# A change to a kernel

A Trainium2 kernel in raw Bass. Each change is traced through the code before it is run; then its result is given, and at the end why.

## The inputs

From the reference program:

~~~python
kernel_name = 'mk_gnn_resnorm_d1_gnn_r8_a0a5e6'
~~~

The reference program's inputs, by name, type and shape:

~~~text
x: float32 [6250, 128]
src: int32 [206250]
dst: int32 [206250]
L0_gnn_W_enc: float32 [128, 128]
L0_gnn_b_enc: float32 [128]
L0_gnn_Wm1: float32 [2, 128, 256]
L0_gnn_bm1: float32 [2, 128]
L0_gnn_Wm2: float32 [2, 128, 128]
L0_gnn_bm2: float32 [2, 128]
L0_gnn_Wu: float32 [2, 128, 256]
L0_gnn_bu: float32 [2, 128]
L0_gnn_gamma: float32 [2, 128]
L0_gnn_beta: float32 [2, 128]
L0_gnn_W_out: float32 [128, 128]
L0_gnn_b_out: float32 [128]
~~~

## The kernel

This version passes the check below. Parts that the changes do not touch are left out, as marked.

~~~python
import numpy as np
FEAT = 128
TILE = 128
TPG = 4
# ... lines 5 to 11 stand in the diff
LEAD = 2
LAYERS = 2
EPS = 1e-5
# ... lines 15 to 24 stand in the diff
    from contextlib import ExitStack
# ... lines 26 to 32 stand in the diff
    with ctx:
        def sb(name, shape, dt=fp32):
            return ctx.enter_context(nc.sbuf_tensor(name, shape, dt))
        def sem(name):
            return ctx.enter_context(nc.semaphore(name))
        a_table = [nc.dram_tensor(f"a_table{l}", (NPAD, FEAT), fp32, kind="Internal").ap() for l in range(LAYERS)]
        b_table = [nc.dram_tensor(f"b_table{l}", (NPAD, PARTS * FEAT), bf16, kind="Internal").ap() for l in range(LAYERS)]
        base_dram = nc.dram_tensor("base_dram", (128, PER_ROW), fp32, kind="Internal").ap()
        xT = sb("xT", [FEAT, NPAD])
        hT = sb("hT", [FEAT, NPAD])
        acc = sb("acc", [FEAT, NPAD])
        degree = sb("degree", [1, NPAD])
# ... lines 45 to 49 left out
        w_enc = sb("w_enc", [FEAT, FEAT])
        w_out = sb("w_out", [FEAT, FEAT])
        w_m1 = sb("w_m1", [FEAT, LAYERS, 2 * FEAT])
        w_m2 = sb("w_m2", [FEAT, LAYERS, FEAT])
        w_uh = sb("w_uh", [FEAT, LAYERS, FEAT])
        w_ua = sb("w_ua", [FEAT, LAYERS, FEAT])
        cols = sb("cols", [FEAT, 2 + 3 * LAYERS])
        bm2_row = sb("bm2_row", [1, LAYERS, FEAT])
        bm1_all = sb("bm1_all", [128, LAYERS, FEAT])
# ... lines 59 to 66 left out
        averager = sb("averager", [128, 128])
        eps_col = sb("eps_col", [128, 1])
        zeros = sb("zeros", [FEAT, CHUNK])
# ... lines 70 to 77 left out
        src_ix = sb("src_ix", [TILE, SLOTS, TPG], i32)
        rows = sb("rows", [TILE, SLOTS, GROUP])
        window = sb("window", [WIN, SLOTS, PARTS * FEAT], bf16)
        onehot = sb("onehot", [TILE, 2, GROUP])
        spread = sb("spread", [WIN, 2, GROUP], bf16)
# ... lines 83 to 93 stand in the diff
        sq = sb("sq", [FEAT, CHUNK])
        std = sb("std", [FEAT, CHUNK])
        rstd = sb("rstd", [FEAT, CHUNK])
        y_out = sb("y_out", [FEAT, CHUNK])
# ... lines 98 to 101 left out
        dst_gf = flat_rows[:, RUN:2 * RUN]
# ... lines 103 to 113 stand in the diff
        iotas_made = sem("iotas_made")
# ... lines 115 to 125 left out
        enc_ready = sem("enc_ready")
        agg_ready = sem("agg_ready")
        agg_copied = sem("agg_copied")
        upd_ready = sem("upd_ready")
        u_ready = sem("u_ready")
        mean_ready = sem("mean_ready")
        dev_ready = sem("dev_ready")
        sq_ready = sem("sq_ready")
        var_ready = sem("var_ready")
        std_ready = sem("std_ready")
        rstd_ready = sem("rstd_ready")
        norm_ready = sem("norm_ready")
        h_ready = sem("h_ready")
        h_kept = sem("h_kept")
        table_ready = sem("table_ready")
        a_staged = sem("a_staged")
        b_full_ready = sem("b_full_ready")
        b_hi_ready = sem("b_hi_ready")
        b_rest_ready = sem("b_rest_ready")
        b_mid_ready = sem("b_mid_ready")
# ... lines 146 to 152 stand in the diff
        proj_ready = sem("proj_ready")
        out_ready = sem("out_ready")
        y_stored = sem("y_stored")
        src_ready = [sem(f"src_ready{k}") for k in range(2)]
        rows_ready = [sem(f"rows_ready{k}") for k in range(SLOTS)]
        window_ready = [sem(f"window_ready{k}") for k in range(SLOTS)]
# ... lines 159 to 162 left out
        pre_ready = sem("pre_ready")
# ... lines 164 to 178 left out
        g_added = sem("g_added")
# ... lines 180 to 195 stand in the diff
                with eng.Fori(0, plain) as b:
                    body(b, BLOCK, None)
            if BESIDE:
                with eng.Fori(LEAD, LEAD + BESIDE) as b:
# ... lines 200 to 212 stand in the diff
            return b * (BLOCK // SLOTS) + i // SLOTS + 1 + layer * -(-(GROUPS - i % SLOTS) // SLOTS)
        def half_fills(layer, b, i):
            first = i % SLOTS // HALF * HALF
            return b * (BLOCK // SLOTS) + i // SLOTS + 1 + layer * -(-(GROUPS - first) // SLOTS)
        def load_starts(engine, b, i, n):
            _, starts = nc.values_load_multi_w_load_instructions(
# ... lines 219 to 233 stand in the diff
            sp.dma_start(xT[:, :], d["xT"]).then_inc(x_in, 16)
            for name, buf in zip(WEIGHTS, (w_enc, w_m1, cols, w_out, w_m2, w_uh, w_ua, bm2_row, floor)):
                view = buf[:, :, :] if len(buf.shape) == 3 else buf[:, :]
                sp.dma_start(view, d[name]).then_inc(inputs_in, 16)
            sp.dma_start(bm1_all[:, :, :], d["bm1"].rearrange("(o l) f -> o l f", o=1).broadcast_to([128, LAYERS, FEAT])
                         ).then_inc(inputs_in, 16)
            sp.dma_start(dst_i[:, :], d["dst_tiles"]).then_inc(dst_in, 16)
            sp.wait_ge(base_found, 1)
            sp.dma_start(base_dram, base[:, :]).then_inc(base_stored, 16)
# ... lines 243 to 262 stand in the diff
                        g, slot = b * BLOCK + i + layer * GROUPS, i % SLOTS
                        if slot == 0:
                            starts = load_starts(mybir.EngineType.SP, b, i, n)
                        if slot % HALF == 0:
                            m = min(HALF, n - i)
                            sp.wait_ge(pre_ready, g + m)
                            sp.nop(nofuse=True)
# ... lines 270 to 280 stand in the diff
                    sp.nop(nofuse=True)
                    sp.dma_start(src_ix[:, 0, :], d["src_tiles"][:, bass.ds(g * TPG, TPG)]).then_inc(g_src_ready, 16)
                    with sp.Fori(0, WINDOWS) as w:
                        sp.wait_ge(g_added, n * WINDOWS + w + 1)
                        sp.nop(nofuse=True)
                        sp.dma_start(window[:, 0, :], b_table[layer][bass.ds(w * WIN, WIN), :]).then_inc(g_window_ready, 16)
            sp.wait_ge(flag_ready, 1)
# ... lines 288 to 295 stand in the diff
                    all_windows(layer)
            sp.wait_ge(y_stored, CHUNKS * 16)
        @block.gpsimd
        def _(pool):
            pool.iota(iota_i[:, :], pattern=[[1, 128]], base=0, channel_multiplier=0).then_inc(iotas_made, 1)
            pool.iota(part_i[:, :], pattern=[[0, 1]], base=0, channel_multiplier=1).then_inc(iotas_made, 1)
# ... lines 302 to 311 stand in the diff
                pool.indirect_dma_start(
                    out=rows[:, slot, t * FEAT:(t + 1) * FEAT], out_offset=None, in_=a_table[layer][:, :],
                    in_offset=bass.IndirectOffsetOnAxis(ap=src_ix[:, slot, t:t + 1], axis=0)).then_inc(done, 16)
            def few_windows(layer):
                def body(b, n, c):
                    for i in range(n):
                        slot = i % SLOTS
                        if slot % HALF == 0:
                            pool.wait_ge(src_ready[slot // HALF], half_fills(layer, b, i) * 16)
                            pool.nop(nofuse=True)
                        pool.wait_ge(pre_ready, b * BLOCK + i + layer * GROUPS + 1)
                        pool.nop(nofuse=True)
                        for t in range(TPG):
                            gather(layer, slot, t, rows_ready[slot])
                in_blocks(pool, body)
            def all_windows(layer):
                with pool.Fori(0, GROUPS) as g:
                    pool.wait_ge(g_src_ready, (g + layer * GROUPS + 1) * 16)
# ... lines 330 to 332 left out
            for layer in range(LAYERS):
# ... lines 334 to 341 stand in the diff
                    few_windows(layer)
                with pool.Else():
# ... lines 344 to 407 stand in the diff
                    last = nc.tensor.transpose(flipped[:, q, at], onehot[:, q, at], ident[:, :])
# ... lines 409 to 428 left out
            def few_windows(layer):
                def flip_group(g, q):
                    pe.wait_ge(onehot_ready, g + SLOTS + 1)
                    pe.wait_ge(spread_ready, g + SLOTS - 1)
                    flip(q, flipped_ready)
                def body(b, n, c):
                    for i in range(n):
                        g, q = b * BLOCK + i + layer * GROUPS, i % 2
                        pe.wait_ge(spread_ready, g + SLOTS + 1)
                        pe.wait_ge(window_ready[i % SLOTS], fills(layer, b, i) * 16)
                        pe.wait_ge(pre_ready, g + SLOTS - 1)
                        pick(i % SLOTS, q, picked_ready)
                        if not is_last(b, i):
                            flip_group(g + 1, 1 - q)
# ... lines 443 to 449 stand in the diff
                        sum_up(q, summed_ready)
# ... lines 451 to 457 stand in the diff
                        n = (g + layer * GROUPS) * WINDOWS + w
# ... lines 459 to 463 left out
                        pe.wait_ge(g_msg_ready, n + 1)
# ... lines 465 to 471 stand in the diff
                with pe.Else():
# ... lines 473 to 547 stand in the diff
                def spread_group(g, q):
                    act.wait_ge(flipped_ready, g + SLOTS + 1)
                    act.wait_ge(picked_ready, g + SLOTS - 1)
                    nc.scalar.activation(spread[:, q, :], flipped[:, q, :], ACT.Copy).then_inc(spread_ready, 1)
                def body(b, n, c):
                    for i in range(n):
                        g, q = b * BLOCK + i + layer * GROUPS, i % 2
                        act.wait_ge(pre_ready, g + SLOTS + 1)
                        act.wait_ge(summed_ready, g + SLOTS - 1)
                        nc.scalar.activation(msg[:, q, :], pre[:, q, :], ACT.Relu).then_inc(msg_ready, 1)
# ... lines 558 to 567 stand in the diff
                        n = (g + layer * GROUPS) * WINDOWS + w
                        act.wait_ge(g_flipped_ready, n + 1)
# ... lines 570 to 576 stand in the diff
                with act.Else():
                    all_windows(layer)
        @block.vector
        def _(dve):
# ... lines 581 to 584 left out
                dve.wait_ge(dve_step, steps[0])
# ... lines 586 to 593 stand in the diff
            nc.vector.memset(eps_col[:, :], EPS)
            nc.vector.memset(zeros[:, :], 0.0)
# ... lines 596 to 608 left out
            dve.wait_ge(inputs_in, LOADS)
            nc.vector.tensor_tensor(unfit[:, 1, :], floor[:, :], base[:, :], ALU.is_gt)
# ... lines 611 to 637 stand in the diff
            nc.vector.tensor_copy(base_row[:, :], base_all[0:1, :]).then_inc(rows_of_base, 1)
            dve.wait_ge(rows_of_base, 1)
            link(nc.vector.tensor_copy(dst_f[:, :], dst_i[:, :]))
            nc.vector.tensor_tensor(rel[:, :].rearrange("p (g t) -> p g t", t=TPG),
                                    dst_f[:, :].rearrange("p (g t) -> p g t", t=TPG),
                                    base_all[:, 0:GROUPS].rearrange("p (g o) -> p g o", o=1).broadcast_to([128, GROUPS, TPG]),
# ... lines 644 to 687 stand in the diff
                    iota[:, :].rearrange("p (o n) -> p o n", o=1).broadcast_to([TILE, TPG, WIN]),
                    rel_cols.rearrange("p (t o) -> p t o", o=1).broadcast_to([TILE, TPG, WIN]), ALU.is_equal)
# ... lines 690 to 695 left out
            def few_windows(layer):
                def onehot_group(g_in_layer, q):
                    dve.wait_ge(summed_ready, g_in_layer + layer * GROUPS + SLOTS - 1)
                    one_hots(rel[:, bass.ds(g_in_layer * TPG, TPG)], q).then_inc(onehot_ready, 1)
                def body(b, n, c):
                    for i in range(n):
                        g, q, slot = b * BLOCK + i + layer * GROUPS, i % 2, i % SLOTS
                        if slot == 0:
                            starts = load_starts(mybir.EngineType.DVE, b, i, n)
                        if not is_last(b, i):
                            onehot_group(b * BLOCK + i + 1, 1 - q)
                        dve.wait_ge(rows_ready[slot], fills(layer, b, i) * (16 * TPG))
                        dve.wait_ge(picked_ready, g + SLOTS + 1)
                        dve.wait_ge(msg_ready, g + SLOTS - 1)
# ... lines 710 to 716 stand in the diff
                onehot_group(0, 0)
# ... lines 718 to 724 stand in the diff
                        n = (g + layer * GROUPS) * WINDOWS + w
                        nc.vector.tensor_scalar(rel_win[:, :], dst_f[:, bass.ds(g * TPG, TPG)],
                                                win_start[:, bass.ds(w, 1)], None, ALU.subtract).then_inc(g_rel_ready, 1)
                        dve.wait_ge(g_rel_ready, n + 1)
                        one_hots(rel_win[:, :], 0).then_inc(g_onehot_ready, 1)
                        dve.wait_ge(g_rows_ready, (g + layer * GROUPS + 1) * (16 * TPG))
# ... lines 731 to 734 left out
# ... lines 735 to 741 stand in the diff
                with dve.Else():
                    all_windows(layer)
def kernel(**inputs):
# ... lines 745 to 747 left out
# ... lines 748 to 754 stand in the diff
        return _np.ascontiguousarray(_np.swapaxes(w, 0, 1))
    xT = _np.zeros((FEAT, npad), a["x"].dtype)
    xT[:, :nodes] = a["x"].T
    src = _np.zeros(groups * GROUP, a["src"].dtype)
# ... lines 759 to 765 stand in the diff
    arrays = {
        "xT": xT,
# ... lines 768 to 783 left out
    d["yT"] = nc.dram_tensor("yT", (FEAT, npad), _mybir.dt.float32, kind="ExternalOutput").ap()
# ... lines 785 to 787 left out
~~~

## The check

Each version is built for the chip and then run in the instruction-level simulator with its race detector on. The run must end, and the outputs must be finite and agree with the reference within bounds. A version can fail by a data race, a semaphore race, a deadlock, NaN or inf, wrong values, a read of memory that it has not written, or a refusal by the build. The simulator fills memory that was never written with NaN and refuses most reads of bytes that still belong to an earlier tile.

## Change 1, to the kernel above

~~~diff
--- before.py
+++ after.py
@@ -5,7 +5,7 @@
 GROUP = TILE * TPG
 WIN = 128
 CHUNK = 256
-SUB = CHUNK // 128
+WIDE = 512
 SLOTS = 8
 HALF = SLOTS // 2
 BLOCK = 2 * SLOTS
@@ -15,10 +15,12 @@
 NO_NODE = 1 << 20
 def sizes(nodes, edges):
     groups = -(-edges // GROUP)
-    chunks = -(-nodes // CHUNK)
+    npad = -(-nodes // WIN) * WIN
+    chunks = -(-npad // CHUNK)
     blocks = (groups - 1) // BLOCK
-    beside = max(0, min(blocks - LEAD, chunks))
-    return groups, chunks, chunks * CHUNK, -(-groups // 128), -(-nodes // WIN), blocks, beside
+    beside = max(0, min(blocks - LEAD, chunks - 1))
+    tail = int(beside == blocks - LEAD and 0 < beside < chunks - 1)
+    return groups, npad, -(-groups // 128), chunks, -(-npad // WIDE), blocks, beside, tail
 def build(nc, d, nodes, edges):
     import concourse.bass as bass
     from concourse import mybir
@@ -26,7 +28,8 @@
     fp32, bf16, i32 = mybir.dt.float32, mybir.dt.bfloat16, mybir.dt.int32
     ALU, ACT = mybir.AluOpType, mybir.ActivationFunctionType
     AX = mybir.AxisListType
-    GROUPS, CHUNKS, NPAD, PER_ROW, WINDOWS, BLOCKS, BESIDE = sizes(nodes, edges)
+    GROUPS, NPAD, PER_ROW, CHUNKS, WIDES, BLOCKS, BESIDE, TAIL = sizes(nodes, edges)
+    WINDOWS = NPAD // WIN
     PARTS = 3
     TOP = NPAD - WIN
     ctx = ExitStack()
@@ -83,11 +86,11 @@
         pre = sb("pre", [TILE, 2, GROUP])
         msg = sb("msg", [TILE, 2, GROUP])
         rel_win = sb("rel_win", [TILE, TPG])
-        h_new = sb("h_new", [FEAT, 2, CHUNK])
-        a_stage = sb("a_stage", [128, 2, CHUNK])
-        b_stage = sb("b_stage", [128, 2, SUB, PARTS, FEAT], bf16)
-        b_full = sb("b_full", [128, CHUNK])
-        b_rest = sb("b_rest", [128, CHUNK])
+        h_new = sb("h_new", [FEAT, 2, WIDE])
+        a_stage = sb("a_stage", [128, 2, WIDE // 128, FEAT])
+        b_stage = sb("b_stage", [128, 2, WIDE // 128, PARTS, FEAT], bf16)
+        b_full = sb("b_full", [128, 2, WIDE // 128, FEAT])
+        b_rest = sb("b_rest", [128, 2, WIDE // 128, FEAT])
         agg_s = sb("agg_s", [FEAT, CHUNK])
         u_s = sb("u_s", [FEAT, CHUNK])
         dev = sb("dev", [FEAT, CHUNK])
@@ -103,11 +106,11 @@
         dst_gv = flat_rows[:, 0:RUN]
         ps = ctx.enter_context(nc.psum_tensor("ps", [128, 8, 512], fp32))
         flipped, picked, summed_ps = ps[:, 0:2, :], ps[:, 2:4, :], ps[:, 4:6, :]
-        by_sub = lambda bank: ps[:, bank, 0:CHUNK].rearrange("p (k f) -> p k f", k=SUB)
-        enc_ps = [ps[:, q, 0:CHUNK] for q in range(2)]
-        a0_ps, b0_ps = [by_sub(2), by_sub(3)], [by_sub(4), by_sub(5)]
+        by_part = lambda bank: ps[:, bank, :].rearrange("p (k f) -> p k f", f=FEAT)
+        enc_ps = [ps[:, q, :] for q in range(2)]
+        a0_ps, b0_ps = [by_part(2), by_part(3)], [by_part(4), by_part(5)]
         agg_ps, upd_ps, mean_ps, var_ps = (ps[:, 6 + k % 2, 0:CHUNK] for k in range(4))
-        a1_ps, b1_ps = by_sub(6), by_sub(7)
+        a1_ps, b1_ps = by_part(6), by_part(7)
         inputs_in = sem("inputs_in")
         x_in = sem("x_in")
         dst_in = sem("dst_in")
@@ -146,7 +149,6 @@
         b_staged = sem("b_staged")
         a0_stored = [sem(f"a0_stored{q}") for q in range(2)]
         b0_stored = [sem(f"b0_stored{q}") for q in range(2)]
-        tables_stored = sem("tables_stored")
         a1_stored = sem("a1_stored")
         b1_stored = sem("b1_stored")
         acc_cleared = sem("acc_cleared")
@@ -180,16 +182,22 @@
         WEIGHTS = ("w_enc", "w_m1", "cols", "w_out", "w_m2", "w_uh", "w_ua", "bm2_row", "floor")
         LOADS = 16 * (len(WEIGHTS) + 1)
         block = ctx.enter_context(nc.Block())
-        def in_chunks(eng, body):
-            pairs = (CHUNKS - 1) // 2
-            if pairs:
-                with eng.Fori(0, pairs) as i:
+        def in_wides(eng, body):
+            pairs = max(1, (WIDES - 2) // 2)
+            for c in range(min(2, WIDES)):
+                body(c, c, 0, width(c))
+            if pairs > 1:
+                with eng.Fori(1, pairs) as i:
                     for q in range(2):
-                        body(i * 2 + q, q)
-            for c in range(2 * pairs, CHUNKS):
-                body(c, c % 2)
-        def is_last_chunk(c):
-            return isinstance(c, int) and c == CHUNKS - 1
+                        body(i * 2 + q, q, i, WIDE)
+            for c in range(2 * pairs, WIDES):
+                body(c, c % 2, c // 2, width(c))
+        def width(c):
+            return NPAD - c * WIDE if isinstance(c, int) and c == WIDES - 1 else WIDE
+        def is_last_wide(c):
+            return isinstance(c, int) and c == WIDES - 1
+        def early(c):
+            return isinstance(c, int) and c < 2
         def in_blocks(eng, body):
             plain = min(LEAD, BLOCKS)
             if plain:
@@ -200,13 +208,17 @@
                     body(b, BLOCK, b - LEAD)
             for b in range(plain + BESIDE, BLOCKS):
                 body(b, BLOCK, None)
-            body(BLOCKS, GROUPS - BLOCKS * BLOCK, None)
-        def in_rest(eng, first, body):
-            if CHUNKS - first > 1:
-                with eng.Fori(first, CHUNKS) as c:
-                    body(c)
-            elif CHUNKS - first == 1:
-                body(first)
+            body(BLOCKS, GROUPS - BLOCKS * BLOCK, BESIDE if TAIL else None)
+        def steps_beside(i, n):
+            return range(i * BLOCK // n, (i + 1) * BLOCK // n)
+        def in_rest(eng, first, step, layer):
+            def body(c, w):
+                for k in range(BLOCK):
+                    step(layer, c, k, w)
+            if CHUNKS - 1 > first:
+                with eng.Fori(first, CHUNKS - 1) as c:
+                    body(c, CHUNK)
+            body(CHUNKS - 1, NPAD - (CHUNKS - 1) * CHUNK)
         def is_last(b, i):
             return isinstance(b, int) and b * BLOCK + i == GROUPS - 1
         def fills(layer, b, i):
@@ -219,15 +231,18 @@
                 base_row[0:1, bass.ds(b * BLOCK + i, min(SLOTS, n - i))], engines=[engine], min_val=0, max_val=TOP,
                 skip_runtime_bounds_check_because="the starts were clamped to 0..TOP where they were found")
             return starts
-        def chunk(buf, c):
-            return buf[:, bass.ds(c * CHUNK, CHUNK)]
+        def chunk(buf, c, w):
+            return buf[:, bass.ds(c * CHUNK, w)]
+        def wide(buf, c, w):
+            return buf[:, bass.ds(c * WIDE, w)]
         def norms(layer, c, again):
             return c if layer == 0 else CHUNKS + c * 2 + again
-        def all_steps(step, layer):
-            def body(c):
-                for k in range(BLOCK):
-                    step(layer, c, k)
-            return body
+        def by_node(table, start, w):
+            return table[bass.ds(start, w), :].rearrange("(k p) f -> p k f", p=128)
+        def a_rows(q, w):
+            return a_stage[:, q, 0:w // 128, :]
+        def b_rows(q, w):
+            return b_stage[:, q, 0:w // 128, :, :].rearrange("p k t f -> p k (t f)")
         @block.sync
         def _(sp):
             sp.dma_start(dst_g, d["dst_groups"]).then_inc(dst_in, 16)
@@ -243,20 +258,18 @@
             sp.wait_ge(base_stored, 16)
             sp.dma_start(base_all[:, :], base_dram.rearrange("(o p) k -> o (p k)", o=1).broadcast_to([128, 128 * PER_ROW])
                          ).then_inc(base_spread, 16)
-            def store_tables(c, q):
-                to = bass.ds(c * CHUNK, CHUNK)
+            def store_tables(c, q, r, w):
                 sp.wait_ge(a_staged, c + 1)
                 sp.nop(nofuse=True)
-                sp.dma_start(a_table[0][to, :].rearrange("(k p) f -> p k f", p=128),
-                             a_stage[:, q, :].rearrange("p (k f) -> p k f", k=SUB)).then_inc(a0_stored[q], 16)
-                sp.wait_ge(b_staged, c + 1 + 2)
-                sp.dma_start(b_table[0][to, :].rearrange("(k p) f -> p k f", p=128),
-                             b_stage[:, q, :, :, :].rearrange("p k t f -> p k (t f)")).then_inc(b0_stored[q], 16)
-                used = (c - q) // 2 + 1
-                sp.wait_ge(a0_stored[q], used * 16)
-                sp.wait_ge(b0_stored[q], used * 16)
-                sp.sem_inc(tables_stored, 1)
-            in_chunks(sp, store_tables)
+                sp.dma_start(by_node(a_table[0], c * WIDE, w), a_rows(q, w)).then_inc(a0_stored[q], 16)
+                if not early(c) or c == 1:
+                    store_b(c - 1, 1 - q, WIDE)
+            def store_b(c, q, w):
+                sp.wait_ge(b_staged, c + 1)
+                sp.nop(nofuse=True)
+                sp.dma_start(by_node(b_table[0], c * WIDE, w), b_rows(q, w)).then_inc(b0_stored[q], 16)
+            in_wides(sp, store_tables)
+            store_b(WIDES - 1, (WIDES - 1) % 2, width(WIDES - 1))
             def few_windows(layer):
                 def body(b, n, c):
                     for i in range(n):
@@ -270,11 +283,20 @@
                             sp.dma_start(src_ix[:, slot:slot + m, :].rearrange("p s t -> p (s t)"),
                                          d["src_tiles"][:, bass.ds((b * BLOCK + i) * TPG, m * TPG)]
                                          ).then_inc(src_ready[slot // HALF], 16)
+                        if i == 0:
+                            for q in range(2) if layer == 0 else ():
+                                sp.wait_ge(b0_stored[q], 16 * ((WIDES + 1 - q) // 2))
+                            if layer:
+                                sp.wait_ge(b1_stored, CHUNKS * 16)
                         sp.wait_ge(picked_ready, g + 1)
                         sp.dma_start(window[:, slot, :], b_table[layer][bass.ds(starts[slot], WIN), :]
                                      ).then_inc(window_ready[slot], 16)
                 in_blocks(sp, body)
             def all_windows(layer):
+                for q in range(2) if layer == 0 else ():
+                    sp.wait_ge(b0_stored[q], 16 * ((WIDES + 1 - q) // 2))
+                if layer:
+                    sp.wait_ge(b1_stored, CHUNKS * 16)
                 with sp.Fori(0, GROUPS) as g:
                     n = g + layer * GROUPS
                     sp.wait_ge(g_added, n * WINDOWS + 1)
@@ -288,8 +310,6 @@
             many = sp.value_load(flag[0:1, 0:1], min_val=0, max_val=1)
             sp.wait_ge(rows_of_base, 1)
             for layer in range(LAYERS):
-                if layer:
-                    sp.wait_ge(b1_stored, CHUNKS * 16)
                 with sp.If(many == 0):
                     few_windows(layer)
                 with sp.Else():
@@ -302,10 +322,6 @@
             pool.iota(win_i[:, :], pattern=[[WIN, WINDOWS]], base=0, channel_multiplier=0).then_inc(iotas_made, 1)
             pool.memset(acc[:, :], 0.0).then_inc(cleared, 1)
             pool.memset(degree[:, :], 0.0).then_inc(cleared, 1)
-            def keep(c, q):
-                pool.wait_ge(h_ready, c + 1)
-                pool.tensor_copy(chunk(hT, c), h_new[:, q, :]).then_inc(h_kept, 1)
-            in_chunks(pool, keep)
             pool.wait_ge(flag_ready, 1)
             many = pool.value_load(flag[0:1, 0:1], min_val=0, max_val=1)
             def gather(layer, slot, t, done):
@@ -334,8 +350,9 @@
                 if layer:
                     pool.wait_ge(a1_stored, CHUNKS * 16)
                 else:
-                    pool.wait_ge(tables_stored, CHUNKS + 2)
-                    pool.nop(nofuse=True)
+                    for q in range(2):
+                        pool.wait_ge(a0_stored[q], 16 * ((WIDES + 1 - q) // 2))
+                        pool.nop(nofuse=True)
                     pool.wait_ge(unfit_found, 1)
                 pool.nop(nofuse=True)
                 with pool.If(many == 0):
@@ -344,64 +361,69 @@
                     all_windows(layer)
         @block.tensor
         def _(pe):
-            def tables(layer, h, a_out, b_out):
+            def tables(layer, h, w, a_out, b_out):
                 for out, of in ((a_out, 0), (b_out, FEAT)):
-                    for k in range(SUB):
+                    for k in range(w // 128):
                         last = nc.tensor.matmul(out[:, k, :], h[:, k * 128:(k + 1) * 128],
                                                 w_m1[:, layer, of:of + FEAT], start=True, stop=True)
                 last.then_inc(table_ready, 1)
-            def encode(c, q):
-                nc.tensor.matmul(enc_ps[q], w_enc[:, :], chunk(xT, c), start=True, stop=True).then_inc(enc_ready, 1)
-            def stage0(c, q):
-                if not is_last_chunk(c):
-                    encode(c + 1, 1 - q)
-                pe.wait_ge(h_ready, c + 1)
-                pe.wait_ge(b_staged, c + 1)
-                tables(0, h_new[:, q, :], a0_ps[q], b0_ps[q])
-            pe.wait_ge(inputs_in, LOADS)
-            pe.wait_ge(x_in, 16)
-            encode(0, 0)
-            in_chunks(pe, stage0)
             pe.wait_ge(consts_made, 1)
             pe.wait_ge(unfit_found, 1)
             nc.tensor.matmul(ps[0:1, 7, 0:1], unfit_any[:, :], ones_col[:, :], start=True, stop=True).then_inc(unfit_counted, 1)
+            def encode(c, q, w):
+                nc.tensor.matmul(enc_ps[q][:, 0:w], w_enc[:, :], wide(xT, c, w), start=True, stop=True).then_inc(enc_ready, 1)
+            def stage0(c, q, r, w):
+                if not is_last_wide(c):
+                    encode(c + 1, 1 - q, width(c + 1))
+                pe.wait_ge(h_ready, c + 1)
+                if not early(c):
+                    pe.wait_ge(a_staged, c - 1)
+                    pe.wait_ge(b_full_ready, c - 1)
+                tables(0, h_new[:, q, :], w, a0_ps[q], b0_ps[q])
+            pe.wait_ge(inputs_in, LOADS)
+            pe.wait_ge(x_in, 16)
+            encode(0, 0, width(0))
+            in_wides(pe, stage0)
             pe.wait_ge(flag_ready, 1)
             many = pe.value_load(flag[0:1, 0:1], min_val=0, max_val=1)
-            pe.wait_ge(b_staged, CHUNKS + 2)
-            def mean(m):
+            pe.wait_ge(b_staged, WIDES)
+            pe.wait_ge(a_staged, WIDES)
+            def mean(m, w):
                 pe.wait_ge(u_ready, m + 1)
-                nc.tensor.matmul(mean_ps, averager[:, :], u_s[:, :], start=True, stop=True).then_inc(mean_ready, 1)
-            def var(m):
+                nc.tensor.matmul(mean_ps[:, 0:w], averager[:, :], u_s[:, 0:w], start=True, stop=True).then_inc(mean_ready, 1)
+            def var(m, w):
                 pe.wait_ge(sq_ready, m + 1)
-                nc.tensor.matmul(var_ps, averager[:, :], sq[:, :], start=True, stop=True).then_inc(var_ready, 1)
-            def step(layer, c, k):
+                nc.tensor.matmul(var_ps[:, 0:w], averager[:, :], sq[:, 0:w], start=True, stop=True).then_inc(var_ready, 1)
+            def step(layer, c, k, w):
                 n = c + layer * CHUNKS
                 if k == 0:
                     if layer == 0:
-                        pe.wait_ge(b_staged, n + CHUNKS + 2)
+                        pe.wait_ge(b_staged, n + WIDES)
                     else:
                         pe.wait_ge(std_ready, norms(layer, c, 0))
-                    nc.tensor.matmul(agg_ps, w_m2[:, layer, :], chunk(acc, c), start=True, stop=False)
-                    nc.tensor.matmul(agg_ps, bm2_row[:, layer, :], chunk(degree, c), start=False, stop=True
+                    nc.tensor.matmul(agg_ps[:, 0:w], w_m2[:, layer, :], chunk(acc, c, w), start=True, stop=False)
+                    nc.tensor.matmul(agg_ps[:, 0:w], bm2_row[:, layer, :], chunk(degree, c, w), start=False, stop=True
                                      ).then_inc(agg_ready, 1)
-                    nc.tensor.matmul(upd_ps, w_uh[:, layer, :], chunk(hT, c), start=True, stop=False)
+                    nc.tensor.matmul(upd_ps[:, 0:w], w_uh[:, layer, :], chunk(hT, c, w), start=True, stop=False)
                 elif k == 1:
                     pe.wait_ge(agg_copied, n + 1)
-                    nc.tensor.matmul(upd_ps, w_ua[:, layer, :], agg_s[:, :], start=False, stop=True).then_inc(upd_ready, 1)
+                    nc.tensor.matmul(upd_ps[:, 0:w], w_ua[:, layer, :], agg_s[:, 0:w], start=False, stop=True
+                                     ).then_inc(upd_ready, 1)
                 elif k == 2:
-                    mean(norms(layer, c, 0))
+                    mean(norms(layer, c, 0), w)
                 elif k == 3:
-                    var(norms(layer, c, 0))
+                    var(norms(layer, c, 0), w)
                 elif k == 5:
-                    pe.wait_ge(h_ready, n + CHUNKS + 1)
+                    pe.wait_ge(h_ready, n + WIDES + 1)
                     if layer == 0:
-                        tables(1, h_new[:, 0, :], a1_ps, b1_ps)
+                        tables(1, h_new[:, 0, :], w, a1_ps, b1_ps)
                     else:
-                        nc.tensor.matmul(agg_ps, w_out[:, :], h_new[:, 0, :], start=True, stop=True).then_inc(proj_ready, 1)
+                        nc.tensor.matmul(agg_ps[:, 0:w], w_out[:, :], h_new[:, 0, 0:w], start=True, stop=True
+                                         ).then_inc(proj_ready, 1)
                 elif k == 6 and layer == 1:
-                    mean(norms(layer, c, 1))
+                    mean(norms(layer, c, 1), w)
                 elif k == 7 and layer == 1:
-                    var(norms(layer, c, 1))
+                    var(norms(layer, c, 1), w)
             def flip(q, done):
                 for t in range(TPG):
                     at = slice(t * 128, (t + 1) * 128)
@@ -443,7 +465,8 @@
                         if c is not None:
                             if i == 0:
                                 pe.wait_ge(added, g + SLOTS)
-                            step(layer, c, i)
+                            for k in steps_beside(i, n):
+                                step(layer, c, k, CHUNK)
                         pe.wait_ge(added, g + SLOTS - 1)
                         count_edges(layer, q)
                         pe.wait_ge(msg_ready, g + SLOTS + 1)
@@ -451,7 +474,7 @@
                 flip_group(layer * GROUPS, 0)
                 in_blocks(pe, body)
                 pe.wait_ge(edges_done, layer + 1)
-                in_rest(pe, BESIDE, all_steps(step, layer))
+                in_rest(pe, BESIDE + TAIL, step, layer)
             def all_windows(layer):
                 with pe.Fori(0, GROUPS) as g:
                     with pe.Fori(0, WINDOWS) as w:
@@ -465,7 +488,7 @@
                         count_edges(layer, 0)
                         sum_up(0, g_summed_ready)
                 pe.wait_ge(edges_done, layer + 1)
-                in_rest(pe, 0, all_steps(step, layer))
+                in_rest(pe, 0, step, layer)
             for layer in range(LAYERS):
                 with pe.If(many == 0):
                     few_windows(layer)
@@ -473,75 +496,77 @@
                     all_windows(layer)
         @block.scalar
         def _(act):
-            def copy_a(n, q, a_out):
+            def copy_a(n, q, w, a_out):
                 act.wait_ge(table_ready, n + 1)
-                nc.scalar.activation(a_stage[:, q, :].rearrange("p (k f) -> p k f", k=SUB),
-                                     a_out, ACT.Copy).then_inc(a_staged, 1)
-            def b_hi(n, q):
+                nc.scalar.activation(a_rows(q, w), a_out[:, 0:w // 128, :], ACT.Copy).then_inc(a_staged, 1)
+            def b_hi(n, q, w):
                 act.wait_ge(b_full_ready, n + 1)
-                nc.scalar.activation(b_stage[:, q, :, 0, :], b_full[:, :].rearrange("p (k f) -> p k f", k=SUB),
-                                     ACT.Copy).then_inc(b_hi_ready, 1)
-            def b_mid(n, q):
+                nc.scalar.activation(b_stage[:, q, 0:w // 128, 0, :], b_full[:, q, 0:w // 128, :], ACT.Copy).then_inc(b_hi_ready, 1)
+            def b_mid(n, q, w):
                 act.wait_ge(b_rest_ready, n + 1)
-                nc.scalar.activation(b_stage[:, q, :, 1, :], b_rest[:, :].rearrange("p (k f) -> p k f", k=SUB),
-                                     ACT.Copy).then_inc(b_mid_ready, 1)
-            def encoded(c, q):
+                nc.scalar.activation(b_stage[:, q, 0:w // 128, 1, :], b_rest[:, q, 0:w // 128, :], ACT.Copy).then_inc(b_mid_ready, 1)
+            def encoded(c, q, w):
                 act.wait_ge(enc_ready, c + 1)
-                act.wait_ge(h_kept, c + 1)
-                nc.scalar.activation(h_new[:, q, :], enc_ps[q], ACT.Identity, bias=cols[:, 0:1]).then_inc(h_ready, 1)
-            def stage0(c, q):
-                if not is_last_chunk(c):
-                    encoded(c + 1, 1 - q)
-                act.wait_ge(tables_stored, c + 1)
-                copy_a(c, q, a0_ps[q])
-                b_hi(c, q)
-                b_mid(c, q)
+                if not early(c):
+                    act.wait_ge(h_kept, c - 1)
+                nc.scalar.activation(h_new[:, q, 0:w], enc_ps[q][:, 0:w], ACT.Identity, bias=cols[:, 0:1]).then_inc(h_ready, 1)
+            def stage0(c, q, r, w):
+                if not is_last_wide(c):
+                    encoded(c + 1, 1 - q, width(c + 1))
+                if not early(c):
+                    act.wait_ge(a0_stored[q], r * 16)
+                copy_a(c, q, w, a0_ps[q])
+                if not early(c) or c == 1:
+                    b_mid(c - 1, 1 - q, WIDE)
+                if not early(c):
+                    act.wait_ge(b0_stored[q], r * 16)
+                b_hi(c, q, w)
             act.wait_ge(inputs_in, LOADS)
-            encoded(0, 0)
-            in_chunks(act, stage0)
+            encoded(0, 0, width(0))
+            in_wides(act, stage0)
+            b_mid(WIDES - 1, (WIDES - 1) % 2, width(WIDES - 1))
             act.wait_ge(flag_ready, 1)
             many = act.value_load(flag[0:1, 0:1], min_val=0, max_val=1)
-            def square(m):
+            for q in range(2):
+                act.wait_ge(a0_stored[q], 16 * ((WIDES + 1 - q) // 2))
+                act.wait_ge(b0_stored[q], 16 * ((WIDES + 1 - q) // 2))
+            def square(m, w):
                 act.wait_ge(dev_ready, m + 1)
-                nc.scalar.activation(sq[:, :], dev[:, :], ACT.Square).then_inc(sq_ready, 1)
-            def root(m):
+                nc.scalar.activation(sq[:, 0:w], dev[:, 0:w], ACT.Square).then_inc(sq_ready, 1)
+            def root(m, w):
                 act.wait_ge(var_ready, m + 1)
-                nc.scalar.activation(std[:, :], var_ps, ACT.Sqrt, bias=eps_col[:, :]).then_inc(std_ready, 1)
-            def step(layer, c, k):
+                nc.scalar.activation(std[:, 0:w], var_ps[:, 0:w], ACT.Sqrt, bias=eps_col[:, :]).then_inc(std_ready, 1)
+            def step(layer, c, k, w):
                 n = c + layer * CHUNKS
-                to = bass.ds(c * CHUNK, CHUNK)
                 if k == 0:
                     act.wait_ge(agg_ready, n + 1)
-                    nc.scalar.activation(agg_s[:, :], agg_ps, ACT.Copy).then_inc(agg_copied, 1)
+                    nc.scalar.activation(agg_s[:, 0:w], agg_ps[:, 0:w], ACT.Copy).then_inc(agg_copied, 1)
                 elif k == 2:
-                    square(norms(layer, c, 0))
+                    square(norms(layer, c, 0), w)
                 elif k == 3:
-                    root(norms(layer, c, 0))
+                    root(norms(layer, c, 0), w)
                 elif k == 5 and layer == 0:
-                    act.wait_ge(h_ready, n + CHUNKS + 1)
-                    nc.scalar.activation(chunk(hT, c), h_new[:, 0, :], ACT.Copy).then_inc(h_kept, 1)
-                    copy_a(n + CHUNKS, 0, a1_ps)
+                    copy_a(n + WIDES, 0, w, a1_ps)
+                    act.wait_ge(a_staged, n + WIDES + 1)
+                    act.dma_start(by_node(a_table[1], c * CHUNK, w), a_rows(0, w)).then_inc(a1_stored, 16)
                 elif k == 6 and layer == 0:
-                    act.wait_ge(a_staged, n + CHUNKS + 1)
-                    act.dma_start(a_table[1][to, :].rearrange("(k p) f -> p k f", p=128),
-                                  a_stage[:, 0, :].rearrange("p (k f) -> p k f", k=SUB)).then_inc(a1_stored, 16)
-                    b_hi(n + CHUNKS, 0)
+                    b_hi(n + WIDES, 0, w)
+                    nc.scalar.activation(chunk(hT, c, w), h_new[:, 0, 0:w], ACT.Copy).then_inc(h_kept, 1)
                 elif k == 7 and layer == 0:
-                    b_mid(n + CHUNKS, 0)
+                    b_mid(n + WIDES, 0, w)
                 elif k == 9 and layer == 0:
-                    act.wait_ge(b_staged, n + CHUNKS + 1 + 2)
-                    act.dma_start(b_table[1][to, :].rearrange("(k p) f -> p k f", p=128),
-                                  b_stage[:, 0, :, :, :].rearrange("p k t f -> p k (t f)")).then_inc(b1_stored, 16)
+                    act.wait_ge(b_staged, n + WIDES + 1)
+                    act.dma_start(by_node(b_table[1], c * CHUNK, w), b_rows(0, w)).then_inc(b1_stored, 16)
                 elif k == 12 and layer == 0:
                     act.wait_ge(a1_stored, (c + 1) * 16)
                     act.wait_ge(b1_stored, (c + 1) * 16)
                 elif k == 6:
-                    square(norms(layer, c, 1))
+                    square(norms(layer, c, 1), w)
                 elif k == 7:
-                    root(norms(layer, c, 1))
+                    root(norms(layer, c, 1), w)
                 elif k == 9:
                     act.wait_ge(out_ready, c + 1)
-                    act.dma_start(d["yT"][:, to], y_out[:, :]).then_inc(y_stored, 16)
+                    act.dma_start(d["yT"][:, bass.ds(c * CHUNK, w)], y_out[:, 0:w]).then_inc(y_stored, 16)
                 elif k == 12:
                     act.wait_ge(y_stored, (c + 1) * 16)
             def few_windows(layer):
@@ -558,10 +583,11 @@
                         if not is_last(b, i):
                             spread_group(g + 1, 1 - q)
                         if c is not None:
-                            step(layer, c, i)
+                            for k in steps_beside(i, n):
+                                step(layer, c, k, CHUNK)
                 spread_group(layer * GROUPS, 0)
                 in_blocks(act, body)
-                in_rest(act, BESIDE, all_steps(step, layer))
+                in_rest(act, BESIDE + TAIL, step, layer)
             def all_windows(layer):
                 with act.Fori(0, GROUPS) as g:
                     with act.Fori(0, WINDOWS) as w:
@@ -570,7 +596,7 @@
                         nc.scalar.activation(spread[:, 0, :], flipped[:, 0, :], ACT.Copy).then_inc(g_spread_ready, 1)
                         act.wait_ge(g_pre_ready, n + 1)
                         nc.scalar.activation(msg[:, 0, :], pre[:, 0, :], ACT.Relu).then_inc(g_msg_ready, 1)
-                in_rest(act, 0, all_steps(step, layer))
+                in_rest(act, 0, step, layer)
             for layer in range(LAYERS):
                 with act.If(many == 0):
                     few_windows(layer)
@@ -586,8 +612,6 @@
             for ring in (onehot_ready, flipped_ready, spread_ready, picked_ready, pre_ready, msg_ready,
                          summed_ready, added):
                 dve.sem_inc(ring, SLOTS)
-            for ring in (b_staged, tables_stored, h_kept):
-                dve.sem_inc(ring, 2)
             dve.sem_inc(g_added, 1)
             nc.vector.memset(ones_col[:, :], 1.0)
             nc.vector.memset(averager[:, :], 1.0 / FEAT)
@@ -611,27 +635,30 @@
             link(nc.vector.tensor_tensor(spans[:, :], gmax[:, :], base[:, :], ALU.subtract))
             link(nc.vector.tensor_scalar(unfit[:, 0, :], spans[:, :], float(WIN), None, ALU.is_ge))
             nc.vector.tensor_reduce(unfit_any[:, :], unfit[:, :, :], AX.XY, ALU.max).then_inc(unfit_found, 1)
-            def b_full_step(stage, n, b_out):
-                dve.wait_ge(table_ready, n + 1)
-                nc.vector.tensor_tensor(b_full[:, :].rearrange("p (k f) -> p k f", k=SUB), b_out,
-                                        bm1_all[:, stage:stage + 1, :].broadcast_to([128, SUB, FEAT]),
-                                        ALU.add).then_inc(b_full_ready, 1)
-            def b_rest_step(n, q):
-                dve.wait_ge(b_hi_ready, n + 1)
-                nc.vector.tensor_tensor(b_rest[:, :].rearrange("p (k f) -> p k f", k=SUB),
-                                        b_full[:, :].rearrange("p (k f) -> p k f", k=SUB), b_stage[:, q, :, 0, :],
-                                        ALU.subtract).then_inc(b_rest_ready, 1)
-            def b_lo_step(n, q):
-                dve.wait_ge(b_mid_ready, n + 1)
-                nc.vector.tensor_tensor(b_stage[:, q, :, 2, :], b_rest[:, :].rearrange("p (k f) -> p k f", k=SUB),
-                                        b_stage[:, q, :, 1, :], ALU.subtract).then_inc(b_staged, 1)
-            def stage0(c, q):
-                b_full_step(0, c, b0_ps[q])
-                b_rest_step(c, q)
-                b_lo_step(c, q)
-            in_chunks(dve, stage0)
             dve.wait_ge(unfit_counted, 1)
             nc.vector.tensor_scalar(flag[:, :], ps[0:1, 7, 0:1], 0.0, None, ALU.is_gt).then_inc(flag_ready, 1)
+            def b_full_step(stage, n, q, w, b_out):
+                dve.wait_ge(table_ready, n + 1)
+                nc.vector.tensor_tensor(b_full[:, q, 0:w // 128, :], b_out[:, 0:w // 128, :],
+                                        bm1_all[:, stage:stage + 1, :].broadcast_to([128, w // 128, FEAT]),
+                                        ALU.add).then_inc(b_full_ready, 1)
+            def b_rest_step(n, q, w):
+                dve.wait_ge(b_hi_ready, n + 1)
+                nc.vector.tensor_tensor(b_rest[:, q, 0:w // 128, :], b_full[:, q, 0:w // 128, :],
+                                        b_stage[:, q, 0:w // 128, 0, :], ALU.subtract).then_inc(b_rest_ready, 1)
+            def b_lo_step(n, q, w):
+                dve.wait_ge(b_mid_ready, n + 1)
+                nc.vector.tensor_tensor(b_stage[:, q, 0:w // 128, 2, :], b_rest[:, q, 0:w // 128, :],
+                                        b_stage[:, q, 0:w // 128, 1, :], ALU.subtract).then_inc(b_staged, 1)
+            def stage0(c, q, r, w):
+                dve.wait_ge(h_ready, c + 1)
+                nc.vector.tensor_copy(wide(hT, c, w), h_new[:, q, 0:w]).then_inc(h_kept, 1)
+                b_full_step(0, c, q, w, b0_ps[q])
+                if not early(c) or c == 1:
+                    b_lo_step(c - 1, 1 - q, WIDE)
+                b_rest_step(c, q, w)
+            in_wides(dve, stage0)
+            b_lo_step(WIDES - 1, (WIDES - 1) % 2, width(WIDES - 1))
             dve.wait_ge(flag_ready, 1)
             many = dve.value_load(flag[0:1, 0:1], min_val=0, max_val=1)
             dve.wait_ge(base_spread, 16)
@@ -644,44 +671,46 @@
                                     ALU.subtract).then_inc(rel_ready, 1)
             dve.wait_ge(rel_ready, 1)
             dve.wait_ge(cleared, 2)
-            def deviation(m):
+            def deviation(m, w):
                 dve.wait_ge(mean_ready, m + 1)
-                nc.vector.tensor_tensor(dev[:, :], u_s[:, :], mean_ps, ALU.subtract).then_inc(dev_ready, 1)
-            def inverse(m):
+                nc.vector.tensor_tensor(dev[:, 0:w], u_s[:, 0:w], mean_ps[:, 0:w], ALU.subtract).then_inc(dev_ready, 1)
+            def inverse(m, w):
                 dve.wait_ge(std_ready, m + 1)
-                nc.vector.reciprocal(rstd[:, :], std[:, :]).then_inc(rstd_ready, 1)
+                nc.vector.reciprocal(rstd[:, 0:w], std[:, 0:w]).then_inc(rstd_ready, 1)
                 dve.wait_ge(rstd_ready, m + 1)
-            def step(layer, c, k):
+            def step(layer, c, k, w):
                 n = c + layer * CHUNKS
                 bu, gamma, beta = (cols[:, 2 + 3 * layer + j:3 + 3 * layer + j] for j in range(3))
                 if k == 1:
                     dve.wait_ge(upd_ready, n + 1)
-                    nc.vector.scalar_tensor_tensor(u_s[:, :], upd_ps, bu, chunk(hT, c), ALU.add, ALU.add).then_inc(u_ready, 1)
+                    nc.vector.scalar_tensor_tensor(u_s[:, 0:w], upd_ps[:, 0:w], bu, chunk(hT, c, w), ALU.add, ALU.add
+                                                   ).then_inc(u_ready, 1)
                     if layer + 1 < LAYERS:
-                        nc.vector.tensor_copy(chunk(acc, c), zeros[:, :]).then_inc(acc_cleared, 1)
+                        nc.vector.tensor_copy(chunk(acc, c, w), zeros[:, 0:w]).then_inc(acc_cleared, 1)
                 elif k == 2:
-                    deviation(norms(layer, c, 0))
+                    deviation(norms(layer, c, 0), w)
                 elif k == 4:
-                    inverse(norms(layer, c, 0))
-                    nc.vector.tensor_tensor(rstd[:, :], rstd[:, :], dev[:, :], ALU.mult).then_inc(norm_ready, 1)
-                    dve.wait_ge(h_kept, (c + 1 if layer == 0 else CHUNKS + 1) + CHUNKS + 1)
+                    inverse(norms(layer, c, 0), w)
+                    nc.vector.tensor_tensor(rstd[:, 0:w], rstd[:, 0:w], dev[:, 0:w], ALU.mult).then_inc(norm_ready, 1)
+                    dve.wait_ge(h_kept, c + WIDES if layer == 0 else CHUNKS + WIDES)
                     dve.wait_ge(norm_ready, n + 1)
-                    nc.vector.tensor_scalar(h_new[:, 0, :], rstd[:, :], gamma, beta, ALU.mult, ALU.add).then_inc(h_ready, 1)
+                    nc.vector.tensor_scalar(h_new[:, 0, 0:w], rstd[:, 0:w], gamma, beta, ALU.mult, ALU.add
+                                            ).then_inc(h_ready, 1)
                 elif k == 5 and layer == 0:
-                    b_full_step(1, n + CHUNKS, b1_ps)
+                    b_full_step(1, n + WIDES, 0, w, b1_ps)
                 elif k == 7 and layer == 0:
-                    b_rest_step(n + CHUNKS, 0)
+                    b_rest_step(n + WIDES, 0, w)
                 elif k == 8 and layer == 0:
-                    b_lo_step(n + CHUNKS, 0)
+                    b_lo_step(n + WIDES, 0, w)
                 elif k == 5:
                     dve.wait_ge(proj_ready, c + 1)
-                    nc.vector.scalar_tensor_tensor(u_s[:, :], agg_ps, cols[:, 1:2], chunk(xT, c), ALU.add, ALU.add
+                    nc.vector.scalar_tensor_tensor(u_s[:, 0:w], agg_ps[:, 0:w], cols[:, 1:2], chunk(xT, c, w), ALU.add, ALU.add
                                                    ).then_inc(u_ready, 1)
                 elif k == 6 and layer == 1:
-                    deviation(norms(layer, c, 1))
+                    deviation(norms(layer, c, 1), w)
                 elif k == 8:
-                    inverse(norms(layer, c, 1))
-                    nc.vector.tensor_tensor(y_out[:, :], rstd[:, :], dev[:, :], ALU.mult).then_inc(out_ready, 1)
+                    inverse(norms(layer, c, 1), w)
+                    nc.vector.tensor_tensor(y_out[:, 0:w], rstd[:, 0:w], dev[:, 0:w], ALU.mult).then_inc(out_ready, 1)
             def one_hots(rel_cols, q):
                 return nc.vector.tensor_tensor(
                     onehot[:, q, :].rearrange("p (t n) -> p t n", t=TPG),
@@ -710,7 +739,8 @@
                         nc.vector.tensor_tensor(pre[:, q, :], rows[:, slot, :], picked[:, q, :], ALU.add
                                                 ).then_inc(pre_ready, 1)
                         if c is not None:
-                            step(layer, c, i)
+                            for k in steps_beside(i, n):
+                                step(layer, c, k, CHUNK)
                         dve.wait_ge(summed_ready, g + SLOTS + 1)
                         dve.wait_ge(added, g + SLOTS)
                         add_sums(layer, starts[slot], q, added)
@@ -718,7 +748,7 @@
                 in_blocks(dve, body)
                 dve.wait_ge(added, (layer + 1) * GROUPS + SLOTS)
                 dve.sem_inc(edges_done, 1)
-                in_rest(dve, BESIDE, all_steps(step, layer))
+                in_rest(dve, BESIDE + TAIL, step, layer)
             def all_windows(layer):
                 with dve.Fori(0, GROUPS) as g:
                     with dve.Fori(0, WINDOWS) as w:
@@ -735,7 +765,7 @@
                         add_sums(layer, w * WIN, 0, g_added)
                         dve.wait_ge(g_added, n + 2)
                 dve.sem_inc(edges_done, 1)
-                in_rest(dve, 0, all_steps(step, layer))
+                in_rest(dve, 0, step, layer)
             for layer in range(LAYERS):
                 with dve.If(many == 0):
                     few_windows(layer)
@@ -748,7 +778,7 @@
     from concourse.bass_utils import run_bass_kernel_spmd as _run
     a = {k.removeprefix("L0_gnn_"): _np.asarray(v) for k, v in inputs.items()}
     nodes, edges = a["x"].shape[0], a["src"].shape[0]
-    groups, chunks, npad, per_row, _, blocks, beside = sizes(nodes, edges)
+    groups, npad, per_row, _, _, _, beside, tail = sizes(nodes, edges)
     def turned(w):
         return _np.ascontiguousarray(_np.swapaxes(w, -1, -2))
     def by_input(w):
@@ -759,7 +789,7 @@
     src[:edges] = a["src"]
     dst = _np.full(128 * per_row * GROUP, NO_NODE, a["dst"].dtype)
     dst[:edges] = a["dst"]
-    begun = _np.clip(_np.arange(128 * per_row) // BLOCK - LEAD + 1, 0, beside)
+    begun = _np.clip(_np.arange(128 * per_row) // BLOCK - LEAD + 1, 0, beside + tail)
     m1 = turned(a["Wm1"])
     u = turned(a["Wu"])
     per_layer = [a[k][l] for l in range(LAYERS) for k in ("bu", "gamma", "beta")]
~~~

### Trace

1. The diff in order:
- `sizes`: NPAD is now a multiple of 128, `WIDES` and `TAIL` are new, and `BESIDE` is capped at chunks-1.
- Buffers: `h_new`, `a_stage`, `b_stage` are widened to 512 columns. `b_full`, `b_rest` get two slots.
- PSUM: `enc_ps` banks 0-1, `a0_ps` 2-3, `b0_ps` 4-5, `a1_ps` 6, `b1_ps` 7, now full banks. `tables_stored` is gone.
- Loops: `in_wides`, `steps_beside`, `in_rest` with a last width, and a tail chunk in the last block.
- SP: the store of B lags by one wide. The waits on `b0_stored` and `b1_stored` move into the layer bodies.
- Pool: the hT copy is removed, and it waits on `a0_stored` directly.
- PE: the flag matmul goes first, followed by wide tables and widths in the steps.
- ACT: B parts are pipelined. In layer 0, `copy_a` and its DMA run at k=5, and the hT copy moves to k=6.
- DVE: the flag comes before stage 0, DVE makes the hT copy, and the initial +2 on three semaphores is removed.
- Host: `begun` is clipped at beside+tail.

2. `in_wides`. WIDES=3: bodies 0 and 1, then c=2. WIDES=7: pairs=2, bodies 0 and 1, loop i=1 gives c=2,3, then 4,5,6. The loop's last c+1 is 2*pairs, at most WIDES-2, so it is full width. `r` is c//2, the count of earlier uses of slot q. One matmul outputs at most 512 fp32, one bank, as the Trainium skill's PSUM page requires.

3. Can stage 0 overwrite PSUM or h_new early? For c=2, `encode(2)` into bank 0 follows PE's wait `h_ready >= 1`, for which ACT has read bank 0. `tables(2)` waits `a_staged >= 1` and `b_full_ready >= 1`, so banks 2 and 4 are free. ACT writes h_new[0] after `enc_ready >= 3`, behind tables(0) on the in-order PE, and after `h_kept >= 1`. These close it.

4. Can stage 0 lock up? At c=2 ACT performs copy_a(2), b_mid(1), waits b0_stored[0] >= 16, then b_hi(2). B store 0 needs b_staged >= 1, from DVE b_lo(0) in stage0(1), which needs b_mid(0), performed in ACT stage0(1). DVE b_lo(1) needs b_mid(1), before ACT's b0 wait. B_rest(2) needs b_hi(2), later on both engines. No cycle. At the end, each engine has its lagging call for WIDES-1.

5. Slots of B. b_full[q] is rewritten after b_rest(c-2), which waited b_hi(c-2). b_rest[q] is rewritten after b_lo(c-2), which waited b_mid(c-2). DVE's read of its own b_full is ordered through b_full_ready and b_hi_ready. The b_stage slot is protected by b0_stored = 16*r, and no newer store can contribute because it needs this staging first.

6. The flag matmul in bank 7 needs `consts_made` and `unfit_found`, and DVE waits `unfit_counted`. DVE reaches `unfit_found` before waiting for PE. No cycle, and bank 7 is next written long after `flag_ready`.

7. Layer-0 steps. PE k=0 waits `b_staged >= n + WIDES`: for n=0 all wides, for n=1 chunk 0 too. DVE's hT copy precedes its b_lo. DVE k=4 waits `h_kept >= c + WIDES`, exactly c earlier chunk copies. ACT's hT write at k=6 follows table_ready, so h_new exists and old hT readers are finished. a_stage[0] is reused after the k=12 wait. Layer 1 chunk 0 waits on `std_ready` with CHUNKS, and intervening layer-1 edge work or `edges_done` covers the remaining layer-0 steps.

8. Tail: with n=14, steps_beside gives 0, 1, ..., then i=6 gives 6,7 and i=13 gives 14,15. All 16 steps occur once, in order. `BESIDE < CHUNKS-1` makes width 256 correct. `begun` reaches BLOCKS-LEAD+1 = BESIDE+1, so the last block is tested against the tail chunk. The final width is 128 or 256.

9. Final store counts: slot 0 has (WIDES+1)//2 stores, slot 1 WIDES//2, matching pool, ACT and SP. The `b0_stored` wait precedes SP's window reads.

10. The removed SP wait. Before, `if layer: sp.wait_ge(b1_stored, CHUNKS * 16)` stood ahead of the whole layer. Now in `few_windows` it stands under `if i == 0`, after `sp.dma_start(src_ix[:, slot:slot + m, :]...)`. What then protects src_ix for layer 1's first half? Only `sp.wait_ge(pre_ready, g + m)`.
 Layer 1, b=0, i=0, m=4: the wait is GROUPS+4. `pre_ready` starts at SLOTS=8, so this needs only GROUPS-4 layer-0 groups finished. Groups GROUPS-4 to GROUPS-1 may still be gathering.

11. Which slots do those occupy? Slot is i % 8 and restarts at each layer. GROUPS%8=0: they sit in slots 4-7 and the new DMA writes 0-3, which is safe. Example GROUPS=174 (remainder 6): groups 170-173 sit in slots 2,3,4,5, so the DMA overwrites slots 2 and 3 while the gathers of 170 and 171 may be reading `src_ix[:, slot, t:t + 1]`. Remainder 1: group GROUPS-1 in slot 0. Remainder 7: slot 3. Every nonzero remainder overlaps half 0.

12. Does another wait order it? SP's last layer-0 window DMA waits `picked_ready >= GROUPS`, meaning only GROUPS-8 picks. `load_starts` reads base_row only. Pool's gathers increment rows_ready, which DVE, not SP, waits on. The b1 wait would have implied everything, since chunk CHUNKS-1 is finished after edges_done, but it comes after the DMA. Nothing orders it. The Trainium skill's DMA page says two DMAs are ordered only by waiting on the completion semaphore, so queue order gives no help.

13. For remainders 1-4 the last layer-0 fill of half 0 begins at group GROUPS-4 or later, so pool's wait on `src_ready[0]` may also be met by the layer-1 increment. For 5-7, finishing group GROUPS-5 puts that wait before it, and only the memory conflict remains. Half 1 at i=4 comes after the b1 wait and is safe.

14. `all_windows` puts its b1 wait before the loop, and g_added serialises it. SBUF growth is about 13 KiB less the saving from a smaller NPAD.

15. Weighing: stage 0, the steps and the tail close. The one open access is the early src_ix load in layer 1, unordered for seven of eight remainders of GROUPS by 8. A remainder of zero would let it pass. The code's handling of a short last block suggests irregular counts. The forecast is a data race on `src_ix`, with a mix-up on `src_ready` as the alternative report.

Verdict before the run: it fails with a data race (chance of passing: 40 in 100).

### Result

The version failed with a data race.

~~~text
RaceCondition: Single-core race (core 0)
WRITE(src_ix) without proper synchronization with prior op READ(src_ix) that updates rows_ready0 to 3216, but this WRITE only waited on rows_ready0 >= 3200. The current op is SDMA packets on HWDGE queue of SP (qSPDynamicHW) engines 0,1,2,3,4,5,6,7,8,9,10,11,12,13,14,15 (#545 on engine 0).
Prior Instruction I-1735 :  PL DMACopy out=[dt.float32@rows_set:[[4096, 128], [1, 128]]] in=[dt.float32@a_table0_set:[[128, 6272], [1, 128]], dt.int32@src_ix_set:[[32, 128], [1, 1]], R[Pool_last_index_1733]] queue=qPoolDynamic mode=Copy oob_is_err=True cce_op=AluOpType.bypass single_packet=False ant_dge_precooked=False  update:S[rows_ready0]+=16
Current Instruction I-679 :  SP DMACopy out=[dt.int32@src_ix_set:[[32, 128], [1, 16]], R64[SP_bcreg0_lo:SP_bcreg0_hi]] in=[dt.int32@in_src_tiles_set:R[SP_tmp_677][[1612, 128], [1, 16]], R64[SP_bcreg0_lo:SP_bcreg0_hi]] queue=qSPDynamicHW mode=Copy oob_is_err=True cce_op=AluOpType.bypass single_packet=False ant_dge_precooked=True  update:S[src_ready0]+=16
~~~

## Trying a fix

Steps 10 to 12 found it. The source row of 1612 gives GROUPS = 403, remainder 3; rows_ready0 at 3216 is group 400's first gather, in slot 0's fill 51. SP's layer-1 src_ix load, issued before the b1_stored wait, is ordered only after 3200, fill 50.

~~~diff
--- before.py
+++ after.py
@@ -272,4 +272,6 @@
             store_b(WIDES - 1, (WIDES - 1) % 2, width(WIDES - 1))
             def few_windows(layer):
+                if layer:
+                    sp.wait_ge(b1_stored, CHUNKS * 16)
                 def body(b, n, c):
                     for i in range(n):
@@ -287,6 +289,4 @@
                             for q in range(2) if layer == 0 else ():
                                 sp.wait_ge(b0_stored[q], 16 * ((WIDES + 1 - q) // 2))
-                            if layer:
-                                sp.wait_ge(b1_stored, CHUNKS * 16)
                         sp.wait_ge(picked_ready, g + 1)
                         sp.dma_start(window[:, slot, :], b_table[layer][bass.ds(starts[slot], WIN), :]
~~~

The last chunk's store of B follows edges_done, hence every layer-0 gather, so the moved wait orders all src_ix loads of layer 1. It needs only layer-0 work, so it adds no cycle. Layer 0 keeps its b0_stored waits. The hidden risk is layer 1 itself, which the run had not finished: TAIL is 1 here, with all 16 steps spread over three groups. The traced waits there close, so a pass is likely. Chance of passing: 84 in 100.

The patched version passed the check.

The run confirms that the moved wait closes the reported race and that TAIL and layer 1 pass behind it; the patched version was not run on a chip. The patch cures the fault and undoes only that move. It gives up the overlap of layer 1's first `src_ix` load with the last stores of layer 1's tables, which layer 0 makes. An SP wait for `edges_done` to reach `layer` before that load would be another place, not tested.

## Why change 1 failed

The gathers run on Pool's DMA queue and the load on SP's. Nothing orders the packets of different rings, and the Trainium skill's DMA page leaves the completion semaphore as the ordering to use, so the load needs a wait that implies the earlier gathers are over. In the starting kernel the `b1_stored` wait stood ahead of the whole layer and did this, since the last layer-0 chunk depends on `edges_done`. A chip could gather with layer-1 indices, so it could be harmed too (not run).

The trace in hindsight. Steps 10 to 12 decided it: the early load, the wait worth GROUPS-4 groups, and the absence of any other SP wait. Their conclusion holds. Step 12 words the rule for two DMAs too widely: within one ring a later packet's write does come after an earlier packet's read. That gives no help here, because the two DMAs are on different queues.

Step 15 left the remainder to a guess about irregular counts; the printed row settles it, with groups 400 to 402 in slots 0 to 2, all inside the load.

Step 13's second fault, a layer-1 increment meeting a layer-0 wait on `src_ready[0]`, is not in the message. The patched version lacks it, since all layer-0 gathers, and so Pool's waits before them, are over before the load.

To carry over. When a wait at a phase boundary is moved below the first load of the next phase, recount the ring wait that remains: if slot numbering restarts and the group count is not a multiple of the slots, groups it leaves unproven can share the slots being refilled.
